# A change to a kernel

A Trainium2 kernel in raw Bass. Each change is traced through the code before it is run; then its result is given, and at the end why.

## The inputs

From the reference program:

~~~python
kernel_name = 'mk_adaln_d1_jaxref_r4_6c6e47'
_drawn_inputs = setup_inputs
def setup_inputs(seed: int=0):
    np.random.seed(seed)
    _w = jnp.asarray
    def _L0_attn_setup():
        import jax, jax.numpy as jnp
        import numpy as np
        D_MODEL = 256
        N_HEADS = 16
        HEAD_DIM = D_MODEL // N_HEADS
        NEG_INF = jnp.float32(-1e+30)
        def _alibi_causal_mask(S, dtype):
            q = jnp.arange(S)[:, None]
            k = jnp.arange(S)[None, :]
            return jnp.where(k <= q, -(q - k).astype(dtype), NEG_INF)
        key = jax.random.key(seed)
        ks = jax.random.split(key, 5)
        B, S, D = (4, 512, D_MODEL)
        scale = 1.0 / np.sqrt(D)
        x = jax.random.normal(ks[0], (B, S, D), dtype=jnp.float32)
        w_qkv = jax.random.normal(ks[1], (3 * D, D), dtype=jnp.float32) * scale
        b_qkv = jnp.zeros((3 * D,), dtype=jnp.float32)
        w_out = jax.random.normal(ks[2], (D, D), dtype=jnp.float32) * scale
        b_out = jnp.zeros((D,), dtype=jnp.float32)
        return {'x': x, 'w_qkv': w_qkv, 'b_qkv': b_qkv, 'w_out': w_out, 'b_out': b_out}
    _L0_attn_in = _L0_attn_setup()
    def _L0_ffn_setup():
        import jax, jax.numpy as jnp
        import numpy as np
        TOP_P = 0.3
        key = jax.random.key(seed)
        k1, k2, k3, k4 = jax.random.split(key, 4)
        B, S, D, H, E = (4, 1024, 256, 256, 8)
        x = jax.random.normal(k1, (B, S, D), dtype=jnp.float32)
        gate_W = jax.random.normal(k2, (E, D), dtype=jnp.float32) / np.float32(np.sqrt(D))
        expert_W = jax.random.normal(k3, (E, H, D), dtype=jnp.float32) / np.float32(np.sqrt(D))
        out_W = jax.random.normal(k4, (D, H), dtype=jnp.float32) / np.float32(np.sqrt(H))
        return {'x': x, 'gate_W': gate_W, 'expert_W': expert_W, 'out_W': out_W}
    _L0_ffn_in = _L0_ffn_setup()
    _L0_c = _w((lambda *s: np.random.randn(*s).astype(np.float32) * 0.05)(32, 256))
    _L0_wmod = _w((lambda *s: np.random.randn(*s).astype(np.float32) * 0.05)(256, 6 * 256) * 256 ** (-0.5))
    _d = {'L0_attn_x': _L0_attn_in['x'], 'L0_attn_w_qkv': _L0_attn_in['w_qkv'], 'L0_attn_b_qkv': _L0_attn_in['b_qkv'], 'L0_attn_w_out': _L0_attn_in['w_out'], 'L0_attn_b_out': _L0_attn_in['b_out'], 'L0_ffn_gate_W': _L0_ffn_in['gate_W'], 'L0_ffn_expert_W': _L0_ffn_in['expert_W'], 'L0_ffn_out_W': _L0_ffn_in['out_W'], 'L0_c': _L0_c, 'L0_wmod': _L0_wmod}
    _x0 = _d['L0_attn_x']
    _d['L0_attn_x'] = jax.random.normal(jax.random.fold_in(jax.random.key(seed), 1), (32, 512, 256), dtype=_x0.dtype)
    del _x0
    return _d
def setup_inputs(seed=0):
    import zlib
    import numpy as np
    out = dict(_drawn_inputs(seed))
    spreads = {'L0_attn_b_qkv': (0.0, 0.294), 'L0_attn_b_out': (0.0, 0.32)}
    factors = {}
    for name, (base, spread) in spreads.items():
        noise = np.random.default_rng([zlib.crc32(name.encode()), seed]).standard_normal(out[name].shape)
        drawn = base * np.exp(spread * noise) if base else spread * noise
        out[name] = jnp.asarray(drawn.astype(out[name].dtype))
    for name, factor in factors.items():
        out[name] = (out[name] * factor).astype(out[name].dtype)
    return out
~~~

## The kernel

This version passes the check below. Parts that the changes do not touch are left out, as marked.

~~~python
from contextlib import ExitStack
import numpy as np
import concourse.bass as bass
from concourse import mybir
F32 = mybir.dt.float32
F16 = mybir.dt.float16
BF16 = mybir.dt.bfloat16
ALU = mybir.AluOpType
ACT = mybir.ActivationFunctionType
AX = mybir.AxisListType
P = 128
WS = 16.0
# ... lines 13 to 17 left out
PE_AT = {
# ... lines 19 to 22 left out
    4: [(0, "qk", 0, 1), (0, "qk", 1, 1), (1, "t2", 0, -2)],
    5: [(1, "t2", 1, -2), (1, "v", 0, 1)],
    6: [(0, "mt", 2, 0), (2, "gate", 0, -2)],
    7: [(0, "pv", 0, 0), (3, "qk", 2, 1), (3, "moe", 0, -2)],
    8: [(3, "mt", 3, 0)],
    9: [(0, "qk", 3, 1), (3, "moe", 1, -2)],
    10: [],
    11: [(0, "pv", 1, 0), (3, "moe", 2, -2)],
    12: [],
    13: [(0, "moe", 3, -2)],
    14: [(0, "v", 1, 1), (0, "mt", 0, 1)],
    15: [(0, "pv", 2, 0)],
}
BANK = {("ta", 0): 1, ("ta", 1): 0, ("mt", 1): 1, ("qk", 0): 1, ("qk", 1): 0, ("t2", 0): 1, ("t2", 1): 0,
        ("mt", 2): 0, ("v", 0): 1, ("gate", 0): 0, ("qk", 2): 0, ("moe", 0): 1, ("mt", 3): 0, ("qk", 3): 1,
        ("moe", 1): 0, ("moe", 2): 0, ("moe", 3): 1, ("mt", 0): 1, ("v", 1): 0, ("out", 0): 0, ("out", 1): 0,
        ("pv", 0): 1, ("pv", 1): 1, ("pv", 2): 0, ("pv", 3): 1}
ACT_AT = {
# ... lines 41 to 43 left out
    4: [(0, "qk_hi", 0, 1), (0, "qk_hi", 1, 1), (1, "hf_c", 0, -2), (1, "hh_c", 0, -2), (2, "hf_c", 1, -2),
# ... lines 45 to 56 left out
DVE_AT = {
# ... lines 58 to 60 left out
    4: [(0, "qk_lo", 0, 1), (1, "qk_lo", 1, 1), (1, "invert", 0, -1)],
    5: [(0, "rmax", 2, 0)],
    6: [(1, "gate_max", 0, -2), (3, "gate_rest", 0, -2)],
    7: [(3, "bn_a", 0, 2), (3, "bn_a", 1, 2), (3, "rmax", 3, 0)],
    8: [(0, "qk_lo", 2, 1), (0, "zs", 0, -2)],
    10: [(0, "qk_lo", 3, 1), (1, "bn_a", 2, 2), (2, "zs", 1, -2), (2, "bn_a", 3, 2)],
    11: [(0, "ag_a", 0, 2)],
    12: [(3, "zs", 2, -2)],
    13: [(1, "zs", 3, -2), (1, "rmax", 0, 1)],
}
POOL_AT = {
# ... lines 72 to 74 left out
    1: [(0, "finish", 1, -1), (0, "x1", 0, 0), (0, "x1", 1, 0), (0, "spread", 0, 2), (0, "spread", 1, 2)],
    6: [(0, "spread", 2, 2)],
}
SP_AT = {
# ... lines 79 to 81 left out
    1: [(0, "load_stack", 2, 2), (0, "load_aug", 0, 2), (0, "store_ou", 1, 1), (0, "store_res", 0, -1),
        (0, "store_ou", 2, 1), (0, "load_gb", 0, 0), (0, "load_stack", 3, 2), (0, "load_ga", 0, 1),
        (0, "load_aug", 1, 2), (0, "store_ou", 3, 1)],
# ... lines 85 to 93 stand in the diff
ST_ROWS = 50
STACK_DMAS = 4
NEG = -1e30
def build(nc, x, w_qkv, b_qkv, w_out, b_out, gate_w, expert_w, out_w, cond, wmod,
          ident_d, mask_d, kaug_d, qaug_d, out):
    NB, S, D = x.shape
    H, HD = 16, 16
    QT = S // P
    DC = D // P
    E = gate_w.shape[0]
    HP = H // 2
    assert (S, D, QT, DC) == (512, 256, 4, 2) and E == 8
    ctx = ExitStack()
    with ctx:
        def sb(name, shape, dt):
            return ctx.enter_context(nc.sbuf_tensor(name, shape, dt))
        def sem(name):
            return ctx.enter_context(nc.semaphore(name))
        def dram(name, shape, dt):
            return nc.dram_tensor(name, shape, dt, kind="Internal").ap()
        ps = ctx.enter_context(nc.psum_tensor("ps", [P, 8, 512], F32))
        ST, MX, MISC = 0, 3, 6
# ... lines 116 to 121 left out
        moe_hi = sb("moe_hi", [P, DC, 2 * D], F16)
        moe_lo = sb("moe_lo", [P, DC, 2 * D], F16)
        gw_hi = sb("gw_hi", [P, DC, E], F16)
        gw_lo = sb("gw_lo", [P, DC, E], F16)
        bqk = sb("bqk", [P, 4], F32)
        bv = sb("bv", [P, DC], F32)
        modT = sb("modT", [P, NB, 8], F32)
# ... lines 129 to 160 left out
        x1 = sb("x1", [P, QT, D], F32)
        xn_c = sb("xn_c", [P, QT, D], F32)
# ... lines 163 to 167 left out
        hf_c = sb("hf_c", [P, DC, S], F32)
# ... lines 169 to 171 left out
        gsub = sb("gsub", [P, QT, E], F32)
        gexp = sb("gexp", [P, QT, E], F32)
        gsum = sb("gsum", [P, QT], F32)
        grec = sb("grec", [P, QT], F32)
        gp = sb("gp", [P, QT, E], F32)
        gtop = sb("gtop", [P, QT, E], F32)
# ... lines 178 to 181 left out
        zs = sb("zs", [P, QT, D], F32)
        zg = sb("zg", [P, QT, D], F32)
        res = sb("res", [P, QT, D], F32)
# ... lines 185 to 187 left out
        def lend(rows, *dims):
            size = int(np.prod(dims))
            got = spare[0:rows, taken[0]:taken[0] + size]
            taken[0] += size
            if len(dims) == 2:
                got = got.rearrange("p (a b) -> p a b", a=dims[0])
# ... lines 194 to 207 stand in the diff
        qk_d = dram("qk_d", [2, 2, P, 3, S], F16)
        ou_d = dram("ou_d", [4 * P, S], F32)
        rz_d = dram("rz_d", [H, S], F32)
        rows_d = dram("rows_d", [NB, 3 * D], F32)
        block = ctx.enter_context(nc.Block())
        s = {}
        def sm(name):
# ... lines 215 to 221 stand in the diff
                     "stack_loaded2", "stack_loaded3", "mxt_ready",
                     "v_ready", "v_evicted", "va_ready", "mx_ready", "mx_read", "mt_ready", "nm_ready",
                     "aug_loaded", "st_ready", "exp_done", "pv_done", "ou_ready", "ou_stored",
# ... lines 225 to 230 left out
        def wait(eng, name, value):
            if value > 0:
                eng.wait_ge(s[name], value)
        READ = {"ta": ("hha_ready", 2), "qk": ("qk_lo", 4), "mt": ("nm_ready", 4), "t2": ("hhc_ready", 2),
                "gate": ("gate_step", 8), "moe": ("zs_ready", 4), "v": ("v_evicted", 2), "out": ("ot_ready", 2),
                "pv": ("ou_ready", 4)}
        def live(b):
            return 0 <= b < NB
        def iterations(eng, one, first=-2):
# ... lines 240 to 250 stand in the diff
        def before(name, n, b):
            at = [k for k, x in enumerate(SIDE) if x[1:3] == (name, n)][0]
            i = b - SIDE[at][3]
# ... lines 254 to 260 stand in the diff
            return (i + 1, t - 8) if t >= 8 else (i, t + 8)
        CHUNK = [[(0, 0, 1), (1, 1, 1), (2, 2, 1), (3, 3, 1)], [(0, 1, 3), (2, 3, 1)], [(1, 2, 2)]]
        PCOL = {0: 4 * P, 1: 8 * P, 2: 7 * P}
        BLOCKS = [4, 4, 2]
        MX_AT = [(0, 5), (11, 1), (7, 1)]
# ... lines 266 to 272 left out
        def _(sp):
            def ld(name, dst, src, **kw):
                sp.dma_start(dst, src, **kw).then_inc(s[name], 16)
            ld("ld_c", c_nat, cond)
            ld("ld_c", ident[:], ident_d)
            sp.dma_start(xa[:], x[0].rearrange("(t p) d -> p t d", p=P)).then_inc(s["xa_loaded"], 16)
            wm = wmod.rearrange("(k p) n -> p k n", p=P)
            ld("ld_m", wm_nat[:, :, 0:2 * D], wm[:, :, 0:2 * D])
# ... lines 281 to 298 stand in the diff
                sp.dma_start(xa[:], x[b].rearrange("(t p) d -> p t d", p=P)).then_inc(s["xa_loaded"], 16)
            def store_qk(b, n):
                wait(sp, "qk_lo", b * 4 + n + 1)
                for g in (n // 2 * 2, n // 2 * 2 + 1):
                    wait(sp, f"stack_loaded{g}", b * STACK_DMAS * 16)
                both = 1 - n % 2
                sp.dma_start(qk_d[n % 2, n // 2, :, both:both + 2, :], qk_st[:, n % 2]).then_inc(
                    s[f"qk_stored{n}"], 16)
                sp.dma_start(qk_d[n % 2, n // 2, :, 2 * (n % 2), :], qk_st[:, n % 2, 0]).then_inc(s[f"qk_stored{n}"], 16)
            def load_stack(b, g):
                c, at = g // 2, 64 * (g % 2)
# ... lines 310 to 314 left out
                src = qk_d[:, c, at:at + 64].rearrange("k (a j r) l t -> k a j (r l) t", a=2, j=2)
                for j in range(2):
                    rows = slice(HALF * j, HALF * j + PARTS)
                    sp.dma_start(qs[rows, pr, :], src[0, :, j].rearrange("a r t -> r a t")).then_inc(done, 16)
                    sp.dma_start(kz[rows, pr, :], src[1, :, j].rearrange("a r t -> r a t")).then_inc(done, 16)
# ... lines 320 to 333 left out
            def load_o(b, _):
                wait(sp, "ou_stored", (b + 1) * 64)
                wait(sp, "om_ready", b * 2)
                src = ou_d.rearrange("(h r) t -> r h t", r=32)[0:HD]
# ... lines 338 to 342 left out
            def load_rz(b, _):
                wait(sp, "rz_stored", (b + 1) * 16)
                wait(sp, "om_ready", b * 2)
                src = rz_d.rearrange("(o h) t -> o h t", o=1).broadcast_to([HD, H, S])
                sp.dma_start(rz[:].rearrange("p c t -> p (c t)"), src).then_inc(s["rz_loaded"], 16)
            def load_c(b, _):
# ... lines 349 to 354 stand in the diff
                sp.dma_start(ga_bc[:], src).then_inc(s["ga_loaded"], 16)
            def load_gb(b, _):
                wait(sp, "zg_ready", b * 2)
                wait(sp, "rows_stored", 16)
                sp.dma_start(gb_bc[:], rows_d[b:b + 1, 2 * D:3 * D].broadcast_to([P, D])).then_inc(
                    s["gb_loaded"], 16)
            def store_res(b, _):
                wait(sp, "res_ready", (b + 1) * 2)
                sp.dma_start(out[b].rearrange("(t p) d -> p t d", p=P), res[:]).then_inc(s["res_stored"], 16)
            steps = dict(load_stack=load_stack, store_ou=store_ou, load_gb=load_gb, load_aug=load_aug, load_c=load_c,
                         store_qk=store_qk, load_a=load_a, load_z=load_z, load_o=load_o, load_ga=load_ga, store_rz=store_rz,
# ... lines 366 to 374 stand in the diff
        @block.tensor
        def _(pe):
            mm = nc.tensor.matmul
            def turn(n, src, rows=P):
                return nc.tensor.transpose(ps[:, n // 4, (n % 4) * P:(n % 4) * P + rows], src, ident[0:rows, 0:rows])
            pe.wait_ge(s["ld_c"], C_LOADS * 16)
            pe.wait_ge(s["set_dve"], SILU)
            for c in range(DC):
                x_ = turn(22 + c, c_silu[:, c * P:(c + 1) * P], NB)
            x_.then_inc(s["set_pe"], 1)
            def modulation(bank, first, parts):
                for n, part in enumerate(parts):
                    for c in range(DC):
                        for k in range(DC):
                            col = part * D + c * P
                            x_ = mm(ps[:, bank, (2 * n + c) * NB:(2 * n + c + 1) * NB], wm_nat[:, k, col:col + P],
                                    c_silu_t[:, k, :], start=(k == 0), stop=(k == DC - 1))
                x_.then_inc(s["set_pe"], 1)
            pe.wait_ge(s["ld_m"], 16)
            pe.wait_ge(s["set_dve"], SILU_T)
            modulation(5, 0, (1, 0))
            pe.wait_ge(s["ld_q"], Q_LOADS * 16)
            for n in range(12):
                x_ = turn(n, wq_nat[:, n % 6, n // 6 * P:(n // 6 + 1) * P])
                if n % 4 == 3:
                    x_.then_inc(s["set_pe"], 1)
            def modulation_b():
                pe.wait_ge(s["ld_w"], W_LOADS * 16)
# ... lines 403 to 428 stand in the diff
                    x_ = mm(dst, a, b, start=(n == 0), stop=(n == len(pairs) - 1))
                return x_
            def to(name, n, b):
# ... lines 432 to 440 stand in the diff
                for t in range(QT):
                    x_ = nc.tensor.transpose(dst[:, t * P:(t + 1) * P], xn_a[:, t, n * P:(n + 1) * P], ident[:])
                x_.then_inc(s["ta_ready"], 1)
            def t2(b, n):
                dst = to("t2", n, b)
                wait(pe, "xnc_ready", (b + 1) * QT)
                for t in range(QT):
# ... lines 448 to 453 stand in the diff
                w = slice(col, col + P)
                pairs = []
                for c in range(DC):
                    pairs += [(wqkv_hi[:, c, w], hh_a[:, c, :]), (wqkv_hi[:, c, w], hl_a[:, c, :]),
# ... lines 458 to 463 stand in the diff
                    t = slice((2 * n + u) * P, (2 * n + u + 1) * P)
                    pairs = []
# ... lines 466 to 468 left out
                    x_ = products(dst[:, u * D:(u + 1) * D], pairs)
                x_.then_inc(s["v_ready"], 1)
            def mt(b, n):
                dst = to("mt", n, b)
                wait(pe, "mxt_ready", b * 4 + n + 1)
                nc.tensor.transpose(dst[0:16, 0:P], mxt[:, n, :], ident[:]).then_inc(s["mt_ready"], 1)
            def out_(b, n):
                dst = to("out", n, b)
                wait(pe, "ol_ready", (b + 1) * 2)
                for u in range(2):
# ... lines 479 to 483 left out
                    x_ = products(dst[:, u * D:(u + 1) * D], pairs)
                x_.then_inc(s["out_ready"], 1)
            def gate(b, _):
                dst = to("gate", 0, b)
                wait(pe, "hlc_ready", (b + 1) * 2)
                for u in range(QT):
# ... lines 490 to 492 left out
                        pairs += [(hh_c[:, c, t], gw_hi[:, c, :]), (hh_c[:, c, t], gw_lo[:, c, :]),
                                  (hl_c[:, c, t], gw_hi[:, c, :])]
# ... lines 495 to 500 stand in the diff
                pairs = []
                for c in range(DC):
                    pairs += [(hh_c[:, c, t], moe_hi[:, c, :]), (hh_c[:, c, t], moe_lo[:, c, :]),
                              (hl_c[:, c, t], moe_hi[:, c, :])]
                products(dst, pairs).then_inc(s["moe_ready"], 1)
            def score(b, h, n, m):
                rows = slice(HALF * (h % 2), HALF * (h % 2) + ST_ROWS)
                half = slice(HALF * (h % 2), HALF * (h % 2) + HALF)
                bank = ps[:, ST + n, :]
                if n == 0 and m < 2:
                    x_ = mm(bank.rearrange("p (t k) -> p t k", t=QT)[:, :, HALF * m:HALF * m + HALF], mask_key(2 + m)[half],
                            EYE[half].rearrange("p (t k) -> p t k", t=QT), start=(m == 0), stop=False)
                else:
                    kt, qt, w = CHUNK[n][m - 2 if n == 0 else m]
                    col = sum(c[2] for c in CHUNK[n][:m - 2 if n == 0 else m]) * P
                    x_ = mm(bank[:, col:col + w * P], kz[rows, h // 2, kt * P:(kt + 1) * P],
                            qs[rows, h // 2, qt * P:(qt + w) * P], start=(n > 0), stop=(n > 0 or m == 5))
                if m == (MOVES[n] if n < 2 else 1) - 1:
                    x_.then_inc(s["st_ready"], 1)
            def row_score(b, pos, h, n, m):
                rows = slice(HALF * (h % 2), HALF * (h % 2) + MX_ROWS)
                half = slice(HALF * (h % 2), HALF * (h % 2) + HALF)
                bank = ps[:, MX + n, :]
                if n == 0 and m < 2:
                    x_ = mm(bank.rearrange("p (t k) -> p t k", t=QT)[:, :, HALF * m:HALF * m + HALF], mask_key(m)[half],
                            EYE[half].rearrange("p (t k) -> p t k", t=QT), start=(m == 0), stop=False)
                else:
                    qt, kt, w, col = ROWS_AT[n][m - 2 if n == 0 else m]
                    x_ = mm(bank[:, col * P:(col + w) * P], qs[rows, h // 2, qt * P:(qt + 1) * P],
                            kz[rows, h // 2, kt * P:(kt + w) * P], start=(n > 0), stop=(n > 0 or m == 5))
                if m == MOVES[n] - 1:
                    x_.then_inc(s["mx_ready"], 1)
            def both(i, t, n):
                bm, pos = max_at(i, t)
                hm = pos ^ 1
                if live(i):
# ... lines 537 to 539 left out
                if live(bm):
                    if pos % 4 == 0 and n == 0:
                        wait(pe, f"stack_loaded{pos // 4}", (bm + 1) * STACK_DMAS * 16)
                    wait(pe, "mx_read", bm * 48 + 3 * pos + n - 2)
                for m in range(MOVES[n]):
                    if live(i) and not (n == 2 and m == 1):
                        score(i, t, n, m)
                    if live(bm):
                        row_score(bm, pos, hm, n, m)
            def weigh(b, g):
                dst = to("pv", g, b)
                wait(pe, "exp_done", b * 48 + 12 * (g + 1))
                wait(pe, "va_ready", b * 4 + g + 1)
                for kt in range(QT):
                    w = (QT - 1 - kt) * P
                    for j in range(4):
                        h = 4 * g + j
                        x_ = mm(dst[32 * j:32 * j + 32, kt * P:(kt + 1) * P], va[:, kt, h, :],
                                prob[:, h % 8, kt * P:(kt + 1) * P], start=(kt == 0), stop=(kt == QT - 1))
                    if w:
                        for j in range(4):
                            h = 4 * g + j
# ... lines 562 to 585 stand in the diff
            act.wait_ge(s["ld_c"], C_LOADS * 16)
            nc.scalar.activation(c_exp, c_nat, ACT.Exp, scale=-1.0).then_inc(s["set_act"], 1)
            act.wait_ge(s["set_ready"], 2)
            act.wait_ge(s["set_dve"], MOD_A)
            def exp(b, h, n):
# ... lines 591 to 593 left out
                at, w = [(0, 512), (512, 512), (1024, 256)][n]
                nc.scalar.activation(prob[:, h % 8, at:at + w], ps[:, ST + n, 0:w], ACT.Exp,
                                     scale=1.0 / FS).then_inc(s["exp_done"], 1)
            def turned(name, ready, mod, hf, hh, hf_sem, hh_sem, hl_sem, users):
                def full(b, n):
                    wait(act, ready, b * 2 + n + 1)
                    wait(act, hl_sem, b * 2)
                    nc.scalar.activation(hf[:, n, :], ps[:, MISC + BANK[name, n], :], ACT.Identity,
                                         bias=modT[:, b, mod + 2 + n:mod + 3 + n],
                                         scale=modT[:, b, mod + n:mod + n + 1]).then_inc(s[hf_sem], 1)
                def high(b, n):
                    wait(act, ready, b * 2 + n + 1)
                    for user, per in users:
                        wait(act, user, b * per)
                    nc.scalar.activation(hh[:, n, :], ps[:, MISC + BANK[name, n], :], ACT.Identity,
                                         bias=modT[:, b, mod + 2 + n:mod + 3 + n],
# ... lines 610 to 615 stand in the diff
                    wait(act, f"qk_stored{n - 2}", (b + 1) * 32)
                else:
                    wait(act, f"qk_stored{n + 2}", b * 32)
                nc.scalar.activation(qk_st[:, k, 0, :], ps[:, MISC + BANK["qk", n], :], ACT.Identity,
                                     bias=bqk[:, 2 * k + n // 2:2 * k + n // 2 + 1]).then_inc(s["qk_hi"], 1)
            def vst_(b, n):
                wait(act, "v_ready", b * 2 + n + 1)
                wait(act, "va_ready", b * 4)
                nc.scalar.activation(vst[:, 2 * n:2 * n + 2, :],
                                     ps[:, MISC + BANK["v", n], :].rearrange("p (u d) -> p u d", u=2),
                                     ACT.Copy, scale=1.0 / WS).then_inc(s["v_evicted"], 1)
            def negm_(b, n):
                wait(act, "mt_ready", b * 4 + n + 1)
                wait(act, "aug_loaded", (b * 4 + n) * 16)
                nc.scalar.activation(negm[:], ps[0:16, MISC + BANK["mt", n], 0:P], ACT.Copy,
                                     scale=-1.0 / FS).then_inc(s["nm_ready"], 1)
            def z0_(b, n):
# ... lines 633 to 635 left out
                nc.scalar.activation(z0[:, n, :], ps[:, MISC + BANK["moe", n], 0:D], ACT.Copy,
                                     scale=scl[:, 0, n:n + 1]).then_inc(s["z0_ready"], 1)
            def sums_out(b, g):
# ... lines 639 to 641 left out
                nc.scalar.activation(ou[:, g, :], ps[:, MISC + BANK["pv", g], :], ACT.Copy).then_inc(s["ou_ready"], 1)
# ... lines 643 to 646 left out
            def o_hi(b, c):
                wait(act, "om_ready", b * 2 + c + 1)
                wait(act, "out_ready", b * 2)
                wait(act, "ol_ready", b * 2)
# ... lines 651 to 660 stand in the diff
            hf_c_, hh_c_ = turned("t2", "t2_ready", 4, hf_c, hh_c, "hfc_ready", "hhc_ready", "hlc_ready",
                                  [("moe_ready", 4), ("gate_ready", 1)])
            steps = dict(hf_a=hf_a_, hh_a=hh_a_, hf_c=hf_c_, hh_c=hh_c_, qk_hi=qk_hi, vst=vst_, negm=negm_, z0=z0_,
# ... lines 664 to 666 left out
        def _(dve):
            v = nc.vector
            k = [0]
            def step(ins):
                k[0] += 1
                ins.then_inc(s["set_dve"], 1)
                dve.wait_ge(s["set_dve"], k[0])
# ... lines 674 to 679 left out
            def aggregate(st, mv, ve, nm, names, norm, rs):
                s_st, s_ag, s_rdy = names
                def whole(b, _):
# ... lines 683 to 688 left out
                    v.tensor_scalar(ve[:], mv[:, :, 1], EPS, None, ALU.add).then_inc(s[s_rdy], 1)
                    v.tensor_scalar(nm[:], mv[:, :, 0], -1.0, None, ALU.mult).then_inc(s[s_rdy], 1)
                return whole
            def qk_lo(b, n):
                wait(dve, "qk_hi", b * 4 + n + 1)
                kk = n % 2
                v.scalar_tensor_tensor(qk_st[:, kk, 1, :], ps[:, MISC + BANK["qk", n], :],
                                       bqk[:, 2 * kk + n // 2:2 * kk + n // 2 + 1], qk_st[:, kk, 0, :], ALU.add,
                                       ALU.subtract).then_inc(s["qk_lo"], 1)
            def ot_(b, n):
# ... lines 699 to 701 left out
                v.tensor_tensor(ot[:, 2 * n:2 * n + 2, :], ps[:, MISC + BANK["out", n], :].rearrange("p (u d) -> p u d", u=2),
                                ga_bc[:, 0:1, :].broadcast_to([P, 2, D]), ALU.mult).then_inc(s["ot_ready"], 1)
            def zs_(b, n):
                wait(dve, "z0_ready", b * 4 + n + 1)
                wait(dve, "zg_ready", b * 2)
                v.scalar_tensor_tensor(zs[:, n, :], ps[:, MISC + BANK["moe", n], D:2 * D], scl[:, 1, n:n + 1], z0[:, n, :],
                                       ALU.mult, ALU.add).then_inc(s["zs_ready"], 1)
            def did(b, m):
                wait(dve, "gate_step", b * 8 + m)
            def spread8(a):
                return a[:].rearrange("p (t o) -> p t o", o=1).broadcast_to([P, QT, E])
            def gate_max(b, _):
                lg = ps[:, MISC + BANK["gate", 0], 0:QT * E].rearrange("p (t e) -> p t e", t=QT)
# ... lines 715 to 718 left out
            def gate_sum(b, _):
                wait(dve, "gate_exp", b + 1)
                v.tensor_reduce(gsum[:], gexp[:], AX.X, ALU.add).then_inc(s["gate_step"], 1)
# ... lines 722 to 728 left out
            def gate_count(b, _):
                did(b, 6)
                v.tensor_reduce(gcnt[:], gtop[:], AX.X, ALU.add).then_inc(s["gate_step"], 1)
                did(b, 7)
                v.tensor_scalar(gcnt0[:], gcnt[:], -1.0 / WS, float(E) / WS, ALU.mult, ALU.add).then_inc(s["gate_step"], 1)
# ... lines 734 to 740 left out
            def gate_rest(b, _):
# ... lines 742 to 745 left out
            def maxima(b, pos, n):
                g, h = pos // 4, pos ^ 1
                at = (h % 2) * 2 + h % 4 // 2
                wait(dve, "mx_ready", b * 48 + 3 * pos + n + 1)
                bank = ps[:, MX + n, 0:BLOCKS[n] * P]
                first, apart = MX_AT[n]
                v.tensor_reduce(mxp[:, g % 2, at, first:first + apart * (BLOCKS[n] - 1) + 1:apart],
                                bank.rearrange("p (m k) -> p m k", k=P), AX.X, ALU.max).then_inc(s["mx_read"], 1)
# ... lines 754 to 762 left out
            steps = dict(
                bn_a=stats(xa, st_a, "xa_loaded", 16, "lna_stats", "xna_ready"),
                bn_c=stats(x1, st_c, "x1_ready", 2, "lnc_stats", "xnc_ready"),
                ag_a=aggregate(st_a, mv_a, ve_a, nm_a, ("lna_stats", "lna_aggr", "lna_ready"), "xna_ready", "rsa_ready"),
                ag_c=aggregate(st_c, mv_c, ve_c, nm_c, ("lnc_stats", "lnc_aggr", "lnc_ready"), "xnc_ready", "rsc_ready"),
                qk_lo=qk_lo, ot=ot_, zs=zs_, gate_max=gate_max, gate_rest=gate_rest, gate_sum=gate_sum, gate_p=gate_p,
                gate_count=gate_count, gate_scale=gate_scale, invert=invert, rmax=rows_max)
            dve.wait_ge(s["ld_c"], C_LOADS * 16)
            dve.wait_ge(s["set_act"], 1)
            step(v.tensor_scalar(c_exp, c_exp, 1.0, None, ALU.add))
            step(v.reciprocal(c_exp, c_exp))
            step(v.tensor_tensor(c_silu, c_exp, c_nat, ALU.mult))
            assert k[0] == SILU
            dve.wait_ge(s["set_pe"], PE_SILU_T)
            flat = ps[:].rearrange("p a b -> p (a b)")
            for c in range(DC):
                step(v.tensor_copy(c_silu_t[:, c, :], flat[:, (22 + c) * P:(22 + c) * P + NB]))
            assert k[0] == SILU_T
            for t in range(QT):
                steps["bn_a"](0, t)
            steps["ag_a"](0, 0)
            def mods(bank, first):
                for n in range(2):
                    src = ps[:, bank, 2 * n * NB:2 * (n + 1) * NB].rearrange("p (c b) -> p c b", c=2)
                    at = first + 2 * n
                    step(v.tensor_scalar(modT[:, :, at:at + 2].rearrange("p b c -> p c b"), src,
                                         1.0 if n % 2 == 0 else 0.0, None, ALU.add))
            def split(hi, lo, src):
                step(v.tensor_scalar(hi, src, WS, None, ALU.mult))
                step(v.scalar_tensor_tensor(lo, src, WS, hi, ALU.mult, ALU.subtract))
            dve.wait_ge(s["set_pe"], PE_MOD_A)
            mods(5, 0)
            assert k[0] == MOD_A
            for n in range(3):
                dve.wait_ge(s["set_pe"], PE_QKV + n + 1)
                at = slice(n * 512, (n + 1) * 512)
                split(wqkv_hi[:].rearrange("p c n -> p (c n)")[:, at], wqkv_lo[:].rearrange("p c n -> p (c n)")[:, at],
                      ps[:, n, :])
            assert k[0] == WQKV
            dve.wait_ge(s["ld_q"], Q_LOADS * 16)
            step(v.tensor_scalar(bqk[:], b_raw, WS, None, ALU.mult))
            step(v.tensor_copy(mk[:], m_nat))
            assert k[0] == FIRST
            dve.wait_ge(s["set_ready"], 2)
            def mods_b():
                dve.wait_ge(s["set_pe"], PE_MOD_B)
                mods(3, 4)
                assert k[0] == MOD_B
                dve.wait_ge(s["ld_w"], W_LOADS * 16)
                for u in range(DC):
                    step(v.tensor_copy(wo_p[:, u, :].rearrange("p (c r a) -> p c r a", c=DC, r=HD),
                                       wo_nat[:, u, :].rearrange("p (a c r) -> p c r a", c=DC, r=HD)))
                assert k[0] == WO_P
            def split_weights():
                dve.wait_ge(s["set_pe"], PE_TURNED)
                split(wo_hi[:].rearrange("p c n -> p (c n)"), wo_lo[:].rearrange("p c n -> p (c n)"), ps[:, 0, :])
                step(v.tensor_copy(wo_f.rearrange("p c n -> p (c n)"), ps[:, 0, :]))
# ... lines 820 to 829 stand in the diff
                step(v.tensor_scalar(g_abs, g_abs, 0.25, None, ALU.max))
                step(v.tensor_tensor(g_abs, g_abs, g_sgn, ALU.mult))
# ... lines 832 to 856 stand in the diff
            q = nc.gpsimd
            def norm(b, xt, xn, ve, nm, rs, ready, rs_sem, xn_sem, turned_sem):
# ... lines 859 to 862 left out
                for t in range(QT):
                    q.tensor_scalar(xn[:, t, :], xt[:, t, :], nm[:, t:t + 1], rs[:, t:t + 1], ALU.add,
# ... lines 865 to 872 left out
            def spread(b, g):
                wait(pool, "v_evicted", (b + 1) * 2)
                wait(pool, "pv_done", b * 4 - (3 - g))
                q.tensor_scalar(va[:, :, 4 * g:4 * g + 4, 0:HD],
                                vst[:, :, 64 * g:64 * g + 64].rearrange("p t (h d) -> p t h d", h=4),
                                1.0, 0.0, ALU.mult, ALU.add).then_inc(s["va_ready"], 1)
# ... lines 879 to 888 left out
            def add_bias(b, _):
# ... lines 890 to 892 left out
                q.tensor_tensor(xg[:], xc[:], ga_bc[:, 1:2, :].broadcast_to([P, QT, D]), ALU.add).then_inc(s["xg_ready"], 1)
            def residual(b, n):
# ... lines 895 to 899 left out
                q.tensor_tensor(x1[:, 2 * n:2 * n + 2, :], ot[:, 2 * n:2 * n + 2, :], xg[:, 2 * n:2 * n + 2, :],
                                ALU.add).then_inc(s["x1_ready"], 1)
            def finish(b, n):
# ... lines 903 to 906 left out
                q.tensor_tensor(zg[:, t, :], zs[:, t, :], gb_bc[:].rearrange("p (o d) -> p o d", o=1).broadcast_to([P, 2, D]),
# ... lines 908 to 910 left out
                q.tensor_tensor(res[:, t, :], zg[:, t, :], x1[:, t, :], ALU.add).then_inc(s["res_ready"], 1)
            def one(i):
                for t in range(SLOTS):
                    play(i, t, POOL_AT, steps)
            steps = dict(
                norm_a=lambda b, _: norm(b, xa, xn_a, ve_a, nm_a, rs_a, "lna_ready", "rsa_ready", "xna_ready", "ta_ready"),
                norm_c=lambda b, _: norm(b, x1, xn_c, ve_c, nm_c, rs_c, "lnc_ready", "rsc_ready", "xnc_ready", "t2_ready"),
# ... lines 918 to 920 left out
            q.memset(neg_half[:], -0.5).then_inc(s["set_ready"], 1)
            pool.wait_ge(s["set_ready"], 1)
            steps["norm_a"](0, 0)
            q.memset(va[:], 1.0)
            q.memset(mxp[:], -3e38).then_inc(s["set_ready"], 1)
            pool.wait_ge(s["set_ready"], 2)
# ... lines 927 to 929 left out
def constants():
    at = np.arange(P)
# ... lines 932 to 953 left out
~~~

## The check

Each version is built for the chip and then run in the instruction-level simulator with its race detector on. The run must end, and the outputs must be finite and agree with the reference within bounds. A version can fail by a data race, a semaphore race, a deadlock, NaN or inf, wrong values, a read of memory that it has not written, or a refusal by the build. The simulator fills memory that was never written with NaN and refuses most reads of bytes that still belong to an earlier tile. The race detector takes semaphore waits and drains, with what follows from them, as order. Queue order serves between TensorE's matmuls and transposes, except in the row-tile case below; on another engine it does not order a compute instruction's write after an earlier compute instruction's read, whatever the distance. It also counts as data races, when nothing orders them, two engines on one PSUM bank and 32-partition quadrant, reads included; two matmuls from different row tiles of one tiling mode into one bank and quadrant; and two Pool instructions in which different Q7 cores both read or both write the same 16 partitions, the cores being counted from each operand's start partition. A wait on an engine's compute instruction covers its earlier compute instructions. Most reads of SBUF or PSUM bytes last written under another tensor's name are refused, padding included.

## Change 1, to the kernel above

~~~diff
--- before.py
+++ after.py
@@ -85,9 +85,10 @@
     2: [(0, "load_z", 0, 1), (0, "load_o", 0, 1)],
     3: [(0, "load_c", 0, 2), (0, "store_rz", 0, 1)],
 }
-C_LOADS, Q_LOADS, W_LOADS = 2, 3, 8
-SILU, SILU_T, MOD_A, WQKV, FIRST, MOD_B, WO_P, WEIGHTS, GAIN, ROWS = 3, 5, 7, 13, 15, 17, 19, 28, 35, 41
-PE_SILU_T, PE_MOD_A, PE_QKV, PE_MOD_B, PE_TURNED, PE_MOE = 1, 2, 2, 6, 7, 8
+C_LOADS, Q_LOADS, W_LOADS, X_LOADS = 2, 3, 4, 6
+SILU, SILU_T, MOD_A, WQKV, FIRST, MOD_B, WO_P, WEIGHTS, GAIN, ROWS = 3, 5, 7, 13, 15, 17, 19, 27, 35, 41
+LATE = {("gate", 0): GAIN, ("moe", 0): GAIN + 2, ("moe", 1): GAIN + 4, ("moe", 2): ROWS}
+PE_SILU_T, PE_MOD_A, PE_QKV, PE_MOD_B, PE_TURNED, PE_LATE = 1, 2, 2, 6, 7, 7
 HALF = 64
 PARTS = 48
 MX_ROWS = 49
@@ -194,14 +195,23 @@
             if len(dims) == 3:
                 got = got.rearrange("p (a b c) -> p a b c", a=dims[0], b=dims[1])
             return got
+        def rows_of(buf, rows, first, *dims):
+            got = buf[:].rearrange("p a b -> p (a b)")[0:rows, first:first + int(np.prod(dims))]
+            if len(dims) == 2:
+                got = got.rearrange("p (a b) -> p a b", a=dims[0])
+            if len(dims) == 3:
+                got = got.rearrange("p (a b c) -> p a b c", a=dims[0], b=dims[1])
+            return got
         wq_nat, wo_nat, ow_nat = lend(P, 6, D), lend(P, DC, D), lend(P, DC, D)
-        ex_nat, g_nat, c_nat = lend(P, 2, DC, D), lend(E, D), lend(NB, D)
-        wm_nat, b_raw, bo_bc = lend(P, DC, 6 * D), lend(P, 4), lend(NB, D)
-        c_exp, c_silu, c_silu_t = lend(NB, D), lend(NB, D), lend(P, DC, NB)
-        g_sgn, g_abs = lend(NB, 2 * D), lend(NB, 2 * D)
-        mrow = res[:].rearrange("p a b -> p (a b)")[0:NB, 0:3 * D]
+        g_nat, c_nat, wm_nat, b_raw = lend(E, D), lend(NB, D), lend(P, DC, 5 * D), lend(P, 4)
+        c_exp, c_silu = lend(NB, D), lend(NB, D)
+        ex_nat = rows_of(zg, P, 0, 2, DC, D)
+        wg_nat = rows_of(x1, P, 0, DC, 2, D)
+        mrow = rows_of(res, NB, 0, 3 * D)
+        c_silu_t, bv_rep = rows_of(xn_c, P, 0, DC, NB), rows_of(xn_c, P, 64, DC, NB)
+        bo_bc, g_sgn = rows_of(xn_c, NB, 128, D), rows_of(xn_c, NB, 384, 2 * D)
+        g_abs = rows_of(hf_c, NB, 0, 2 * D)
         wo_p = oc[:, 0, :].rearrange("p (k d) -> p k d", k=DC)
-        bv_rep = lend(P, DC, NB)
         wo_f = zs[:, 2:4, :]
         m_nat = om[:].rearrange("p a b -> p (a b)")[:, 0:4 * P + 4 * HALF]
         ow_t = zs[:, 0:2, :]
@@ -215,7 +225,7 @@
             if name not in s:
                 s[name] = sem(name)
             return s[name]
-        for name in ("ld_c", "ld_m", "ld_q", "ld_w", "set_dve", "set_pe", "set_act", "set_ready", "rows_stored", "kaug_loaded",
+        for name in ("ld_c", "ld_m", "ld_q", "ld_w", "ld_x", "set_dve", "set_pe", "set_act", "set_ready", "rows_stored", "kaug_loaded",
                      "xa_loaded", "lna_stats", "lna_aggr", "lna_ready", "rsa_ready", "xna_ready",
                      "ta_ready", "hfa_ready", "hha_ready", "hla_ready", "qk_ready", "qk_hi", "qk_lo",
                      "qk_stored0", "qk_stored1", "qk_stored2", "qk_stored3", "stack_loaded0", "stack_loaded1",
@@ -240,11 +250,13 @@
             for i in range(first, NB + 2):
                 one(i)
         early = ("load_a", "bn_a", "ag_a", "norm_a")
-        def play(i, t, table, steps, part=None):
+        def play(i, t, table, steps, part=None, late={}):
             for place in range(4):
                 for at, name, n, off in table.get(t, []):
                     if at == place and live(i + off) and not (name in early and i + off == 0):
                         steps[name](i + off, n)
+                    elif at == place and i + off == -2 and (name, n) in late:
+                        late[name, n]()
                 if part is not None and place < 3:
                     part(i, t, place)
         SIDE = [(t, name, n, off) for t in range(SLOTS) for at, name, n, off in sorted(PE_AT.get(t, []), key=lambda x: x[0])]
@@ -254,7 +266,7 @@
             for back in range(1, 3 * len(SIDE)):
                 laps, k = divmod(at - back, len(SIDE))
                 _, other, m, off = SIDE[k]
-                if BANK[other, m] == BANK[name, n] and live(i + off + laps):
+                if BANK[other, m] == BANK[name, n] and (live(i + off + laps) or i + off + laps == -2 and (other, m) in LATE):
                     return other, m, i + off + laps
             return None
         def max_at(i, t):
@@ -281,18 +293,20 @@
             ld("ld_q", wq_nat, w_qkv.rearrange("(k p) d -> p k d", p=P))
             ld("ld_q", b_raw, b_qkv[0:2 * D].rearrange("(c p) -> p c", p=P), allow_slow_non_contiguous=True)
             ld("ld_q", m_nat, mask_d)
-            ld("ld_w", wm_nat[:, :, 2 * D:6 * D], wm[:, :, 2 * D:6 * D])
+            ld("ld_w", wm_nat[:, :, 3 * D:5 * D], wm[:, :, 3 * D:5 * D])
             ld("ld_w", wo_nat, w_out.rearrange("(k p) d -> p k d", p=P))
             ld("ld_w", ow_nat, out_w.rearrange("(k p) d -> p k d", p=P))
-            for e in range(2):
-                ld("ld_w", ex_nat[:, e], expert_w[e].rearrange("(k p) d -> p k d", p=P))
             ld("ld_w", g_nat, gate_w)
-            ld("ld_w", bo_bc, b_out.rearrange("(o d) -> o d", o=1).broadcast_to([NB, D]))
-            ld("ld_w", bv[:], b_qkv[2 * D:3 * D].rearrange("(a c r) -> r a c", c=DC, r=HD), allow_slow_non_contiguous=True)
             for j in range(2):
                 at = HALF * j + PARTS
                 sp.dma_start(kz[at:at + 2, :, :], kaug_d).then_inc(s["kaug_loaded"], 16)
                 sp.dma_start(qs[at:at + 1, :, :], qaug_d).then_inc(s["kaug_loaded"], 16)
+            for n, part in enumerate((2, 5)):
+                ld("ld_x", wg_nat[:, :, n, :], wm[:, :, part * D:(part + 1) * D])
+            for e in range(2):
+                ld("ld_x", ex_nat[:, e], expert_w[e].rearrange("(k p) d -> p k d", p=P))
+            ld("ld_x", bo_bc, b_out.rearrange("(o d) -> o d", o=1).broadcast_to([NB, D]))
+            ld("ld_x", bv[:], b_qkv[2 * D:3 * D].rearrange("(a c r) -> r a c", c=DC, r=HD), allow_slow_non_contiguous=True)
             sp.wait_ge(s["kaug_loaded"], 64)
             def load_a(b, _):
                 wait(sp, "xna_ready", b * QT)
@@ -349,6 +363,9 @@
                 wait(sp, "xg_ready", b)
                 sp.dma_start(xc[:], x[b].rearrange("(t p) d -> p t d", p=P)).then_inc(s["xc_loaded"], 16)
             def load_ga(b, _):
+                if b == 0:
+                    wait(sp, "set_dve", ROWS)
+                    sp.dma_start(rows_d, mrow).then_inc(s["rows_stored"], 16)
                 wait(sp, "ot_ready", b * 2)
                 wait(sp, "rows_stored", 16)
                 src = rows_d[b:b + 1, 0:2 * D].rearrange("o (k d) -> o k d", k=2).broadcast_to([P, 2, D])
@@ -366,9 +383,6 @@
                          load_rz=load_rz, store_res=store_res)
             def one(i):
                 for t in range(SLOTS):
-                    if (i, t) == (-1, 0):
-                        wait(sp, "set_dve", ROWS)
-                        sp.dma_start(rows_d, mrow).then_inc(s["rows_stored"], 16)
                     play(i, t, SP_AT, steps)
             iterations(sp, one)
             wait(sp, "res_stored", NB * 16)
@@ -403,26 +417,12 @@
                 modulation(3, 2, (4, 3))
             def turn_weights():
                 pe.wait_ge(s["set_dve"], WO_P)
-                for n, part in enumerate((2, 5)):
-                    for k in range(DC):
-                        mm(ps[0:NB, 2, n * D:(n + 1) * D], c_silu_t[:, k, :],
-                           wm_nat[:, k, part * D:(part + 1) * D], start=(k == 0), stop=(k == DC - 1))
                 for c in range(DC):
                     for k in range(DC):
                         turn(c * 2 + k, wo_p[:, k, c * P:(c + 1) * P])
                         turn(4 + c * 2 + k, ow_nat[:, k, c * P:(c + 1) * P])
                 for c in range(DC):
                     x_ = turn(16 + c, g_nat[:, c * P:(c + 1) * P], E)
-                x_.then_inc(s["set_pe"], 1)
-            def experts():
-                pe.wait_ge(s["set_dve"], GAIN)
-                for c in range(DC):
-                    for e in range(2):
-                        for k in range(DC):
-                            mm(ps[:, ST + c, e * D:(e + 1) * D], ex_nat[:, e, k, c * P:(c + 1) * P],
-                               ow_t[:, k, :], start=(k == 0), stop=(k == DC - 1))
-                for c in range(DC):
-                    x_ = mm(ps[0:NB, ST + 2, 0:D], bv_rep[:, c, :], wo_f[:, c, :], start=(c == 0), stop=(c == DC - 1))
                 x_.then_inc(s["set_pe"], 1)
             def products(dst, pairs):
                 for n, (a, b) in enumerate(pairs):
@@ -432,9 +432,35 @@
                 prev = before(name, n, b)
                 if prev is not None:
                     pname, pn, pb = prev
+                    if pb == -2:
+                        wait(pe, "set_dve", LATE[pname, pn])
+                        return ps[:, MISC + BANK[name, n], :]
                     rd, per = READ[pname]
                     wait(pe, rd, pb * per + (2 if pname == "gate" else pn + 1))
                 return ps[:, MISC + BANK[name, n], :]
+            def gate_rows():
+                dst = to("gate", 0, -2)
+                pe.wait_ge(s["ld_x"], X_LOADS * 16)
+                for n in range(2):
+                    for k in range(DC):
+                        x_ = mm(dst[0:NB, n * D:(n + 1) * D], c_silu_t[:, k, :], wg_nat[:, k, n, :], start=(k == 0),
+                                stop=(k == DC - 1))
+                x_.then_inc(s["set_pe"], 1)
+            def experts(c):
+                dst = to("moe", c, -2)
+                for e in range(2):
+                    for k in range(DC):
+                        x_ = mm(dst[:, e * D:(e + 1) * D], ex_nat[:, e, k, c * P:(c + 1) * P], ow_t[:, k, :],
+                                start=(k == 0), stop=(k == DC - 1))
+                x_.then_inc(s["set_pe"], 1)
+            def bias_row():
+                dst = to("moe", 2, -2)
+                pe.wait_ge(s["set_dve"], GAIN)
+                for c in range(DC):
+                    x_ = mm(dst[0:NB, 0:D], bv_rep[:, c, :], wo_f[:, c, :], start=(c == 0), stop=(c == DC - 1))
+                x_.then_inc(s["set_pe"], 1)
+            late = {("gate", 0): gate_rows, ("moe", 0): lambda: experts(0), ("moe", 1): lambda: experts(1),
+                    ("moe", 2): bias_row}
             def ta(b, n):
                 dst = to("ta", n, b)
                 wait(pe, "xna_ready", (b + 1) * QT)
@@ -448,6 +474,8 @@
                     x_ = nc.tensor.transpose(dst[:, t * P:(t + 1) * P], xn_c[:, t, n * P:(n + 1) * P], ident[:])
                 x_.then_inc(s["t2_ready"], 1)
             def qk(b, n):
+                if (b, n) == (0, 0):
+                    pe.wait_ge(s["set_dve"], WQKV)
                 dst = to("qk", n, b)
                 wait(pe, "hla_ready", (b + 1) * 2)
                 col = (n % 2) * D + (n // 2) * P
@@ -458,6 +486,8 @@
                               (wqkv_lo[:, c, w], hh_a[:, c, :])]
                 products(dst, pairs).then_inc(s["qk_ready"], 1)
             def v_(b, n):
+                if (b, n) == (0, 0):
+                    pe.wait_ge(s["set_dve"], WQKV)
                 dst = to("v", n, b)
                 wait(pe, "hla_ready", (b + 1) * 2)
                 for u in range(2):
@@ -495,6 +525,8 @@
                     x_ = products(dst[:, u * E:(u + 1) * E], pairs)
                 x_.then_inc(s["gate_ready"], 1)
             def moe(b, n):
+                if (b, n) == (0, 0):
+                    pe.wait_ge(s["set_dve"], ROWS)
                 dst = to("moe", n, b)
                 wait(pe, "hlc_ready", (b + 1) * 2)
                 t = slice(n * P, (n + 1) * P)
@@ -562,24 +594,20 @@
                             mm(dst[32 * j:32 * j + 32, (kt + 1) * P:S], va[:, kt, h, :],
                                prob[:, h % 8, PCOL[kt]:PCOL[kt] + w], start=False, stop=False)
                 x_.then_inc(s["pv_done"], 1)
-            steps = dict(ta=ta, t2=t2, qk=qk, v=v_, mt=mt, out=out_, gate=gate, moe=moe, pv=weigh)
+            def qk_first(b, n):
+                if (b, n) == (0, 0):
+                    modulation_b()
+                qk(b, n)
+                if (b, n) == (0, 1):
+                    turn_weights()
+            steps = dict(ta=ta, t2=t2, qk=qk_first, v=v_, mt=mt, out=out_, gate=gate, moe=moe, pv=weigh)
             def one(i):
-                if i == 0:
-                    pe.wait_ge(s["set_dve"], ROWS)
                 for t in range(SLOTS):
-                    if (i, t) == (-1, 3):
-                        modulation_b()
-                    if (i, t) == (-1, 4):
-                        pe.wait_ge(s["set_dve"], WQKV)
-                    if (i, t) == (-1, 5):
-                        turn_weights()
                     if (i, t) == (-1, 8):
                         pe.wait_ge(s["set_dve"], WEIGHTS)
                         pe.wait_ge(s["set_ready"], 2)
                         pe.wait_ge(s["kaug_loaded"], 64)
-                    if (i, t) == (-1, 11):
-                        experts()
-                    play(i, t, PE_AT, steps, both)
+                    play(i, t, PE_AT, steps, both, late)
             iterations(pe, one)
         @block.scalar
         def _(act):
@@ -610,6 +638,8 @@
                                          scale=modT[:, b, mod + n:mod + n + 1]).then_inc(s[hh_sem], 1)
                 return full, high
             def qk_hi(b, n):
+                if (b, n) == (0, 0):
+                    act.wait_ge(s["set_dve"], FIRST)
                 wait(act, "qk_ready", b * 4 + n + 1)
                 k = n % 2
                 if n >= 2:
@@ -651,10 +681,8 @@
                 nc.scalar.activation(oh[:, c, :], om[:, c, :], ACT.Copy).then_inc(s["oh_ready"], 1)
             def one(i):
                 if i == 0:
-                    act.wait_ge(s["set_dve"], ROWS)
+                    act.wait_ge(s["set_dve"], WEIGHTS)
                 for t in range(SLOTS):
-                    if (i, t) == (-1, 4):
-                        act.wait_ge(s["set_dve"], FIRST)
                     play(i, t, ACT_AT, steps, lambda i, t, n: live(i) and exp(i, t, n))
             hf_a_, hh_a_ = turned("ta", "ta_ready", 0, hf_a, hh_a, "hfa_ready", "hha_ready", "hla_ready",
                                   [("v_ready", 2), ("qk_ready", 4)])
@@ -820,10 +848,12 @@
                 step(v.tensor_copy(ow_t.rearrange("p c n -> p (c n)"), ps[:, 1, :]))
                 for c in range(DC):
                     split(gw_hi[:, c, :], gw_lo[:, c, :], ps[:, 4, c * P:c * P + E])
-                step(v.tensor_copy(bv_rep, bv[:].rearrange("p (c o) -> p c o", o=1).broadcast_to([P, DC, NB])))
                 assert k[0] == WEIGHTS
             def gains():
-                g = ps[0:NB, 2, :]
+                dve.wait_ge(s["ld_x"], X_LOADS * 16)
+                step(v.tensor_copy(bv_rep, bv[:].rearrange("p (c o) -> p c o", o=1).broadcast_to([P, DC, NB])))
+                dve.wait_ge(s["set_pe"], PE_LATE + 1)
+                g = ps[0:NB, MISC + BANK["gate", 0], :]
                 step(v.tensor_scalar(g_sgn, g, 0.0, 2.0, ALU.is_ge, ALU.mult))
                 step(v.tensor_scalar(g_sgn, g_sgn, -1.0, None, ALU.add))
                 step(v.tensor_tensor(g_abs, g, g_sgn, ALU.mult))
@@ -832,25 +862,28 @@
                 step(v.tensor_scalar(mrow[:, 0:D], g_abs[:, 0:D], 1.0 / WS, None, ALU.mult))
                 step(v.tensor_copy(mrow[:, 2 * D:3 * D], g_abs[:, D:2 * D]))
                 assert k[0] == GAIN
-            def split_experts():
-                dve.wait_ge(s["set_pe"], PE_MOE)
-                for c in range(DC):
-                    split(moe_hi[:, c, :], moe_lo[:, c, :], ps[:, ST + c, :])
-                step(v.tensor_tensor(bo_bc, ps[0:NB, ST + 2, 0:D], bo_bc, ALU.add))
+            def split_experts(c):
+                dve.wait_ge(s["set_pe"], PE_LATE + 2 + c)
+                split(moe_hi[:, c, :], moe_lo[:, c, :], ps[:, MISC + BANK["moe", c], :])
+                assert k[0] == LATE["moe", c]
+            def gate_bias():
+                dve.wait_ge(s["set_pe"], PE_LATE + 4)
+                step(v.tensor_tensor(bo_bc, ps[0:NB, MISC + BANK["moe", 2], 0:D], bo_bc, ALU.add))
                 step(v.tensor_tensor(mrow[:, D:2 * D], g_abs[:, 0:D], bo_bc, ALU.mult))
                 assert k[0] == ROWS
+            late = {("gate_rest", 0): gains, ("zs", 0): lambda: split_experts(0), ("zs", 1): lambda: split_experts(1),
+                    ("zs", 2): gate_bias}
+            def qk_lo_first(b, n):
+                if (b, n) == (0, 0):
+                    mods_b()
+                qk_lo(b, n)
+                if (b, n) == (0, 1):
+                    split_weights()
+            steps["qk_lo"] = qk_lo_first
             def one(i):
                 for t in range(SLOTS):
-                    if (i, t) == (-1, 4):
-                        mods_b()
-                    if (i, t) == (-1, 5):
-                        split_weights()
-                    if (i, t) == (-1, 9):
-                        gains()
-                    if (i, t) == (-1, 13):
-                        split_experts()
                     bm, pos = max_at(i, t)
-                    play(i, t, DVE_AT, steps, lambda i, t, n: live(bm) and maxima(bm, pos, n))
+                    play(i, t, DVE_AT, steps, lambda i, t, n: live(bm) and maxima(bm, pos, n), late)
             iterations(dve, one)
         @block.gpsimd
         def _(pool):
~~~

### Trace

1. Hunks in order.
- Constants: `W_LOADS` 8 to 4, new `X_LOADS` = 6, `WEIGHTS` 28 to 27, a `LATE` table, `PE_LATE` = 7.
- Scratch: `ex_nat` moves to `zg`, `wg_nat` to `x1`; `c_silu_t`, `bv_rep`, `bo_bc` and `g_sgn` move to `xn_c`; `g_abs` moves to `hf_c`; `wm_nat` shrinks to 5*D columns.
- New semaphore `ld_x`; `play` gains `late`; `before` recognises late users.
- SP: loads regrouped; the `rows_d` store moves into `load_ga`.
- PE: gate rows, experts and bias row become side steps in banks 6 and 7; `modulation_b` and `turn_weights` surround the first qk steps; the wait for `ROWS` at i = 0 goes.
- ACT: the wait at i = 0 drops from `ROWS` to `WEIGHTS`; the `FIRST` wait moves into `qk_hi`.
- DVE: the matching steps move in the same way.

2. Do the loads add up? `ld_w` covers wm, wo, ow and g: 4, or 64. `ld_x` covers two wm parts, two experts, bo and bv: 6, or 96. Modulation reads parts 1, 0 from `ld_m` and parts 4, 3 from `wm_nat[:, :, 3 * D:5 * D]`. Parts 2 and 5 are read only from `wg_nat`. Every read column is loaded.

3. Do the DVE counts match the assertions? FIRST is 15; `mods(3, 4)` gives 17, two `wo_p` copies 19. `split_weights` adds 2 + 1 + 1 + 4 = 27. `gains` adds `bv_rep` 28, sign 29 and 30, abs 31, max 32, mult 33, then two mrow writes 35. The experts give 37 and 39, the bias 40 and 41. All assertions hold.

4. PE increments: silu turn 1, first modulation 2, qkv turns 3 to 5, second modulation 6, turned weights 7. At i = 0 the late steps run in slots 6, 7, 9 and 11: 8, 9, 10, 11. DVE waits for 8, then `PE_LATE + 2 + c` = 9 and 10, then 11. DVE places them at slots 6, 8, 10 and 12, in the same order.

5. Does `late` fire once? The test is `i + off == -2` with a listed name. Gate, moe, gate_rest and zs all have offset -2, so only i = 0 matches. At i = -1 the sum is -3.

6. Scratch extents in fp32 words: `xn_c` has 1024. `c_silu_t` takes 0 to 64 with NB = 32, `bv_rep` 64 to 128, `bo_bc` 128 to 384, `g_sgn` 384 to 896. None overlap. `ex_nat` and `wg_nat` each take 1024 of 1024; `g_abs` takes 512 of 1024 on 32 partitions. The lent total falls from 9092 to 6148 words.

7. Can `x1` or `xn_c` be overwritten before the late reads? The Pool table writes `x1` for b = 0 in its own iteration 0, although gate_rows is also in PE iteration 0. Residual takes `ot`, written by DVE `ot_`, from bank data of PE `out_`. `out_` for b = 0 needs all four pv groups, of which pv 2 is PE slot 15 of i = 0, after gate_rows in slot 6 and bias_row in slot 11. Residual's own waits are left out, but its reads of `ot` need this chain in the passing kernel. `norm_c` follows `lnc_ready`, whose DVE work comes after `x1_ready`, so also after the DVE late steps. The suspicion closes.

8. `zg` is written by `finish` only after `zs`, and real zs for b = 0 follows `moe(0, 0)`, which has `pe.wait_ge(s["set_dve"], ROWS)`. `hf_c` for b = 0 follows `t2_ready`, hence `xnc_ready`. `ow_t` and `wo_f` lie in `zs`, protected by the same ROWS wait. `mrow` in `res`: `finish` needs `gb_bc`, and SP issues `load_gb` after waiting on `rows_stored`.

9. PSUM bank 6 at i = 0. Mt 2 is in slot 6, and gate_rows waits for `nm_ready` 3 through `to`. Qk 2 in slot 7 finds gate at -2 and waits for 35. Mt 3 follows with `qk_lo`. `experts(1)` in slot 9 waits for `nm_ready` 4. `bias_row` in slot 11 finds moe 1 and waits for 39. V 1 in slot 14 finds moe 2 and waits for 41. Bank 7: `experts(0)` waits for pv 0's `ou_ready`, and qk 3 in slot 9 waits for 37. Each DVE read ends before the next PE write, as the Trainium skill's PSUM page requires per bank and quadrant.

10. Two start groups in one bank: `experts` finishes e = 0 in columns 0 to 255 before e = 1 starts. The PSUM page says `first_mm` clears bits, not data, so the finished half survives. Gate_rows is alike.

11. Could the blocking waits form a cycle? DVE at i = 0, slot 6, place 3 waits for gate_rows, at PE slot 6, place 2, whose needs are `ld_x` and mt 2. Rmax 2 is DVE slot 5. PE qk 2 in slot 7 then waits for gains, which need nothing later from PE. Zs 0 in DVE slot 8 precedes PE slot 9's need; zs 1 in slot 10 precedes bias_row; zs 2 in slot 12 precedes slot 14. None loops back.

12. SP: the store waits for ROWS inside `load_ga` for b = 0, in SP iteration -1, slot 1. Could it hold back a load that DVE needs? In that list `store_ou` 2 for b = 0 comes earlier, and it needs pv 2 at PE slot 15, which is behind v 1 at slot 14 and its wait for 41. Thus ROWS is already reached when SP arrives. Nothing new is held back.

13. Start of the pipeline, i = -1, slot 4: PE runs `modulation_b` (6), waits for WQKV, does qk 0 and qk 1, then waits for WO_P. DVE runs `mods_b` to 19, qk_lo 0 and 1, then waits for 7. ACT waits for FIRST = 15, reached earlier. PE reaches 7 without needing qk_lo. `turn_weights` overwrites banks 0 and 1 after 19, past the qkv splits at 13.

14. Removed ROWS waits: PE still waits for WEIGHTS at slot 8 of i = -1, which covers DVE reads of banks 0, 1, 3 and 4. ACT's WEIGHTS wait follows the last reads of all remaining lent scratch, since set_pe 7 precedes 27. The buffer behind `spare` is left out; every lent lifetime now ends by that count. Conditioning columns 4 to 7 of `modT` are complete at 17.

15. Weighing: no certain fault was found. The riskiest new access is PE's read of `wg_nat` in `x1` against Pool's residual write, closed by the out and `ot` chain from `x_.then_inc(s["out_ready"], 1)`. Left-out aliases and waits leave some doubt. The forecast is a pass.

Verdict before the run: it passes the check (chance of passing: 86 in 100).

### Result

The version passed the check. It also gave the right result on a Trainium2 chip.

## Why change 1 passed

A near version failed with a data race:

~~~text
RaceCondition: Single-core race (core 0)
READ(bv) without proper synchronization with prior op WRITE(bv) that updates ld_x to 96, but this READ only waited on ld_x >= 0. The prior op is SDMA packets on HWDGE queue of SP (qSPDynamicHW) engines 0,1,2,3,4,5,6,7,8,9,10,11,12,13,14,15 (#20 on engine 0).
Prior Instruction I-72 :  SP DMACopy out=[dt.float32@bv_set:[[2, 128], [1, 2], [1, 1]]] in=[dt.float32@in_L0_attn_b_qkv_set+512:[[1, 16], [16, 16], [1, 1]]] queue=qSPDynamicHW mode=Copy oob_is_err=True cce_op=AluOpType.bypass single_packet=False ant_dge_precooked=False  update:S[ld_x]+=16
[cut]
~~~

From that version to this one:

~~~diff
--- before.py
+++ after.py
@@ -86,6 +86,6 @@
     3: [(0, "load_c", 0, 2), (0, "store_rz", 0, 1)],
 }
-C_LOADS, Q_LOADS, W_LOADS, X_LOADS = 2, 3, 4, 7
-SILU, SILU_T, MOD_A, WQKV, FIRST, MOD_B, WO_P, WEIGHTS, GAIN, ROWS = 3, 5, 7, 13, 15, 17, 19, 28, 35, 41
+C_LOADS, Q_LOADS, W_LOADS, X_LOADS = 2, 3, 4, 6
+SILU, SILU_T, MOD_A, WQKV, FIRST, MOD_B, WO_P, WEIGHTS, GAIN, ROWS = 3, 5, 7, 13, 15, 17, 19, 27, 35, 41
 LATE = {("gate", 0): GAIN, ("moe", 0): GAIN + 2, ("moe", 1): GAIN + 4, ("moe", 2): ROWS}
 PE_SILU_T, PE_MOD_A, PE_QKV, PE_MOD_B, PE_TURNED, PE_LATE = 1, 2, 2, 6, 7, 7
@@ -456,4 +456,5 @@
             def bias_row():
                 dst = to("moe", 2, -2)
+                pe.wait_ge(s["set_dve"], GAIN)
                 for c in range(DC):
                     x_ = mm(dst[0:NB, 0:D], bv_rep[:, c, :], wo_f[:, c, :], start=(c == 0), stop=(c == DC - 1))
@@ -848,7 +849,8 @@
                 for c in range(DC):
                     split(gw_hi[:, c, :], gw_lo[:, c, :], ps[:, 4, c * P:c * P + E])
-                step(v.tensor_copy(bv_rep, bv[:].rearrange("p (c o) -> p c o", o=1).broadcast_to([P, DC, NB])))
                 assert k[0] == WEIGHTS
             def gains():
+                dve.wait_ge(s["ld_x"], X_LOADS * 16)
+                step(v.tensor_copy(bv_rep, bv[:].rearrange("p (c o) -> p c o", o=1).broadcast_to([P, DC, NB])))
                 dve.wait_ge(s["set_pe"], PE_LATE + 1)
                 g = ps[0:NB, MISC + BANK["gate", 0], :]
~~~

The easiest place to break was `bv`. Its load moved from the `ld_w` group to the last of six `ld_x` DMAs, and DVE reads it when it builds `bv_rep`. In this version `gains` first runs `dve.wait_ge(s["ld_x"], X_LOADS * 16)`, that is 96, and only then copies `bv`. The Trainium skill's DMA page says that only the full completion increment shows that the data has landed.

The near version copied `bv` at the end of `split_weights`, which waits for no `ld_x`. Its message names that pair: a read of `bv` that "only waited on ld_x >= 0" against the SP write that brings `ld_x` to 96. The kernel before the change was protected by `dve.wait_ge(s["ld_w"], W_LOADS * 16)` in `mods_b`, when `bv` belonged to `ld_w`.

The near version also had `X_LOADS` = 7. With the six loads that the message's 96 confirms, a wait for 112 could never be met. That likely hang was not run to.

With the copy moved, WEIGHTS is 27, the copy is step 28 and GAIN stays 35. Bank 6 orders the PE reader: `bias_row` calls `to("moe", 2, -2)`, which waits for `LATE["moe", 1]`, 39. `experts` reads `ex_nat` behind the full `ld_x` wait of `gate_rows` on the same engine.

The trace in hindsight. The forecast was right. Steps 2, 3, 4 and 9 carried the pass: 6 `ld_x` loads make 96, `bv_rep` is step 28, and bank 6 orders `bias_row` behind 39. The trace never set the DVE read of `bv` against the `ld_x` wait in `gains`, the very place where the near version raced. Step 15 named `wg_nat` in `x1` as the riskiest access instead. Steps 7, 8 and 14 rested partly on left-out waits and table lines; the pass settles those doubts for the check.

To carry over. When a change moves a DMA load to another semaphore or moves a copy that reads its buffer, find each reader's wait on the new semaphore before the read, and recount both the loads behind that wait and the step constants.
